# A change to a kernel

A Trainium2 kernel in raw Bass. Each change is traced through the code before it is run; then its result is given, and at the end why.

## The inputs

The reference program's inputs, by name, type and shape:

~~~text
L0_attn_X: float32 [1, 2048, 256]
L0_attn_ln_g: float32 [256]
L0_attn_ln_b: float32 [256]
L0_attn_Wq: float32 [256, 256]
L0_attn_bq: float32 [256]
L0_attn_Wk: float32 [256, 256]
L0_attn_bk: float32 [256]
L0_attn_Wv: float32 [256, 256]
L0_attn_bv: float32 [256]
L0_attn_Wo: float32 [256, 256]
L0_attn_bo: float32 [256]
L0_ffn_SU_ug: float32 [256]
L0_ffn_SU_dp: float32 [1024]
L0_ffn_Wscale_ug: float32 [2048]
L0_ffn_Wscale_dp: float32 [256]
L0_ffn_W_up: float32 [1024, 256]
L0_ffn_W_gate: float32 [1024, 256]
L0_ffn_W_down: float32 [256, 1024]
~~~

## The kernel

This version passes the check below. Parts that the changes do not touch are left out, as marked.

~~~python
import concourse.bass as bass
from concourse import mybir
from contextlib import ExitStack
SEQ, D, HEADS, INTER = 2048, 256, 16, 1024
P = 128
DH = D // HEADS
TILES = SEQ // P
BW = 512
BLOCKS = SEQ // BW
TPB = BW // P
DC = D // P
IC = INTER // P
HG = 4
GROUPS = HEADS // HG
EPS = 1e-5
NEG = -1.0e30
LOWEST = -3.0e38
Q_SLOTS = (0, 0, 0, 1, 1, 2)
K_SLOTS = (0, 1, 2, 0, 1, 0)
ROWS = len(Q_SLOTS) * DH
MROWS = 3
NSLOT = 2 + BLOCKS - 1
PRING = 4
AVLAG = 2
C_G, C_B, C_BQ, C_BK, C_SUG, C_SDP, C_WUG, C_WDP = 0, 2, 4, 6, 8, 10, 18, 34
NCOLS = 36
LEAD = 10
MAX_TILES = ([10], [11, 12, 13], [14, 15], list(range(LEAD)))
def max_jobs(i):
    full, rem = divmod(i, TPB)
    jobs = [("diag", (0, 1, 2, 3), i * P, P, 0)]
    per = BW // (rem * P) if rem else 0
    for h in range(0, HG, per) if rem else ():
        jobs.append(("part", tuple(range(h, h + per)), full * BW, rem * P, 1))
    for f in range(full):
        for h in range(HG):
            jobs.append(("part", (h,), f * BW, BW, 2 + f))
    return jobs
def tile_steps(i):
    steps = [("max", i, k) for k in range(len(max_jobs(i)))]
    if i % TPB == TPB - 1:
        steps.append(("rowmax", i // TPB))
    return steps
def group_steps(last):
    steps, waiting = [], []
    pend_T, pend_norm = None, None
    for b in range(BLOCKS):
        work = []
        for i in MAX_TILES[b]:
# ... lines 50 to 57 left out
            work += more
        units = TPB * (b + 1)
        tail = 0
        if b == BLOCKS - 1 and not last:
            tail = len(tile_steps(LEAD - 1)) + len(tile_steps(LEAD - 2))
        body = len(work) - tail
        at = 0
        for j in range(units):
            steps.append(("exp", b, j))
            upto = body * (j + 1) // units
            steps += work[at:upto]
            at = upto
# ... lines 70 to 91 left out
def first_steps():
    steps, pend = [], None
    for i in range(LEAD):
        steps += tile_steps(i)
        if pend is not None:
            steps.append(("rowmaxT", pend))
            pend = None
        if i % TPB == TPB - 1:
            pend = i // TPB
    return steps
FIRST = first_steps()
FIRST_MAX = sum(s[0] == "max" for s in FIRST)
FIRST_RM = sum(s[0] == "rowmax" for s in FIRST)
GROUP_MAX = sum(len(max_jobs(i)) for i in range(TILES))
GROUP_UNITS = sum(TPB * (b + 1) for b in range(BLOCKS))
assert GROUP_MAX % 2 == 0 and GROUP_UNITS % PRING == 0
def unit_no(b, j):
    return sum(TPB * (x + 1) for x in range(b)) + j
def diag_no(b, j):
    return TPB * b + (j - TPB * b) + 1
def build(nc, X, ln_g, ln_b, Wq, bq, Wk, bk, Wv, bv, Wo, bo, SU_ug, SU_dp, Ws_ug, Ws_dp,
          W_up, W_gate, W_down, had, out):
    f32, bf16, f32r = mybir.dt.float32, mybir.dt.bfloat16, mybir.dt.float32r
    ALU = mybir.AluOpType
    ACT = mybir.ActivationFunctionType
    AX = mybir.AxisListType
# ... lines 118 to 120 left out
    with ctx:
        sem_of = {}
        def sem(name):
            sem_of[name] = ctx.enter_context(nc.semaphore(name))
            return sem_of[name]
        size = {f32: 4, f32r: 4, bf16: 2}
        top = [(nc.sbuf_base + 63) // 64 * 64]
        def area(nbytes):
            at = top[0]
            top[0] += (nbytes + 63) // 64 * 64
            return at
        def put(name, shape, dt, at=None):
            n = size[dt]
            for s in shape[1:]:
                n *= s
            if at is None:
                at = area(n)
            return nc.alloc_sbuf_tensor_at(name, shape, dt, offset=at), at + n
        def sb(name, shape, dt):
            return put(name, shape, dt)[0]
# ... lines 141 to 164 left out
        QA, _ = put("QA", [P, 2, HG, SEQ], bf16, a_ops)
        KA, _ = put("KA", [P, 2, HG, SEQ], bf16, a_ops + 2 * HG * SEQ * 2)
        a_v = area(TILES * D * 4)
        V, _ = put("V", [P, TILES, D], f32, a_v)
        a_vg = area(TILES * HG * 32 * 4)
        VG, _ = put("VG", [P, TILES, HG, 32], f32, a_vg)
        a_pr = area(PRING * HG * BW * 4)
        PR, _ = put("PR", [P, PRING, HG, BW], f32, a_pr)
# ... lines 173 to 175 left out
        O, _ = put("O", [P, TILES, D], f32, a_o)
        WUG = sb("WUG", [P, 2 * IC * D], f32)
        WD = sb("WD", [P, IC * D], f32)
# ... lines 179 to 188 left out
        WT, _ = put("WT", [P, DC, 2 * INTER], f32, a_pr)
        WDx, _ = put("WDx", [P, DC, INTER], f32, a_pr + 16384)
        WDT, _ = put("WDT", [P, IC, D], f32, a_pr)
# ... lines 192 to 201 left out
        UGl, n = put("UGl", [P, DC, 2 * INTER], f32r, n)
        Dh, n = put("Dh", [P, IC, D], f32r, a_v)
        Dl, n = put("Dl", [P, IC, D], f32r, n)
        OTh, n = put("OTh", [P, DC, BW], f32r, a_vg)
        OTl, n = put("OTl", [P, DC, BW], f32r, n)
# ... lines 207 to 214 left out
        psS = ctx.enter_context(nc.psum_tensor("psS", [P, 2, BW], f32))
        psT = ctx.enter_context(nc.psum_tensor("psT", [P, 4, BW], f32))
        psA = ctx.enter_context(nc.psum_tensor("psA", [P, BW], f32))
        psM = ctx.enter_context(nc.psum_tensor("psM", [P, BW], f32))
        psMb = psM[:, :].bitcast(bf16)
        scr = nc.dram_tensor("scr", (2, 3, D, SEQ), bf16, kind="Internal").ap()
# ... lines 221 to 241 left out
        mrows_in = [sem(f"mrows_in{i}") for i in range(2)]
        scores, probs, masked, av_done, av_out = (sem(n) for n in
            ("scores", "probs", "masked", "av_done", "av_out"))
        avT_done, recip_ready, norm_done = sem("avT_done"), sem("recip_ready"), sem("norm_done")
        xre_in, wo_in, xb_ready, wsplit_hi, wsplit = (sem(n) for n in
            ("xre_in", "wo_in", "xb_ready", "wsplit_hi", "wsplit"))
        oT, oT_hi, oT_split, o_proj, x1_ready = (sem(n) for n in
            ("oT", "oT_hi", "oT_split", "o_proj", "x1_ready"))
        var2, rstd2, xh2_ready, x2T, x2_hi, x2_split = (sem(n) for n in
            ("var2", "rstd2", "xh2_ready", "x2T", "x2_hi", "x2_split"))
        ug_mm, silu_ready, h_ready, h_hi, h_split, down_k, y_ready, y_out = (sem(n) for n in
            ("ug_mm", "silu_ready", "h_ready", "h_hi", "h_split", "down_k", "y_ready", "y_out"))
        block = ctx.enter_context(nc.Block())
        def at(t, par, *rest):
            v = t[rest[0], ds(par, 1), rest[1], rest[2]]
            return v.rearrange("p a n -> p (a n)")
        QK_ROUNDS = [(b, w, half) for b in range(BLOCKS) for w in range(2) for half in range(DC)]
        def down_bank(t):
            return (psS[:, 0, 0:D], psS[:, 1, 0:D], psA[:, 0:D], psM[:, 0:D])[t]
        @block.sync
        def _(sp):
            x_t = X.rearrange("a (t p) f -> p (a t) f", p=P)
            for b in range(BLOCKS):
                sp.dma_start(xin[:, b * TPB:(b + 1) * TPB, :],
                             x_t[:, b * TPB:(b + 1) * TPB, :]).then_inc(x_in[b], 16)
                if b == 0:
                    for c, v in ((C_G, ln_g), (C_B, ln_b), (C_BQ, bq), (C_BK, bk), (C_SUG, SU_ug),
                                 (C_SDP, SU_dp), (C_WUG, Ws_ug), (C_WDP, Ws_dp)):
                        v = v.rearrange("(c p) -> c p", p=P)
                        sp.dma_start(rows[c:c + v.shape[0], :], v).then_inc(rows_in, 16)
            for w, src in enumerate((Wq, Wk, Wv)):
                sp.dma_start(wa_raw[:, w, :, :], src.rearrange("(c p) n -> p c n", p=P)).then_inc(wa_in, 16)
            for dst, src in ((bv_all, bv), (bo_all, bo)):
                sp.dma_start(dst[:, :], src.rearrange("(a n) -> a n", a=1).to_broadcast([P, D]))\
                  .then_inc(bias_in, 16)
            sp.dma_start(hadp[:, :], had).then_inc(had_in, 16)
            for n, src in enumerate((W_up, W_gate)):
                sp.dma_start(wug_raw[:, n * IC:(n + 1) * IC, :],
                             src.rearrange("(t o) f -> o t f", o=P)).then_inc(wffn_in, 16)
            sp.dma_start(wd_raw, W_down.rearrange("(c o) i -> o c i", o=P)).then_inc(wffn_in, 16)
            for r, (b, w, half) in enumerate(QK_ROUNDS):
                sp.wait_ge(parts_ready, r + 1)
                sp.dma_start(scr[w, :, half * P:(half + 1) * P, b * BW:(b + 1) * BW]
                             .rearrange("s f n -> f s n"), parts[:, r % 3, :, :]).then_inc(scr_out[r % 3], 16)
            for i in range(3):
                sp.wait_ge(scr_out[i], 16 * len(QK_ROUNDS[i::3]))
            def load_group(g):
                for w, (dst, slots) in enumerate(((QA, Q_SLOTS), (KA, K_SLOTS))):
                    for s, part in enumerate(slots):
                        src = scr[w, part, ds(g * (HG * DH), HG * DH), :].rearrange("(h d) n -> d h n", d=DH)
                        sp.dma_start(dst[s * DH:(s + 1) * DH, ds(g % 2, 1), :, :]
                                     .rearrange("d a h n -> d (a h) n"), src).then_inc(ops_in, 16)
            def store_max(g, b, n):
                sp.wait_ge(mrows_ready, n + 1)
                for h in range(HG):
                    dst = QA[ROWS:ROWS + MROWS, ds(g % 2, 1), h, b * BW:(b + 1) * BW]\
                        .rearrange("m a (t q) -> m (a t) q", t=TPB)
                    sp.dma_start(dst, mrows[h * MROWS * TPB:(h + 1) * MROWS * TPB, b % 2, :])\
                      .then_inc(mrows_in[b % 2], 16)
            load_group(0)
            for s in FIRST:
                if s[0] == "rowmaxT":
                    store_max(0, s[1], s[1])
            def group(g, last):
                if not last:
                    sp.wait_ge(av_done, g * GROUP_UNITS)
                    sp.wait_ge(ops_in, (g + 1) * (16 * 12))
                    load_group(g + 1)
                n = 0
                for s in group_steps(last):
                    if s[0] == "rowmaxT":
                        nxt = s[1] * TPB + TPB - 1 < LEAD
                        store_max(g + 1 if nxt else g, s[1], g * BLOCKS + FIRST_RM + n)
                        n += 1
            with sp.Fori(0, GROUPS - 1) as g:
                group(g, False)
            group(GROUPS - 1, True)
            sp.wait_ge(av_done, GROUPS * GROUP_UNITS)
            sp.dma_start(X1[:, :, :], x_t).then_inc(xre_in, 16)
            sp.dma_start(wo_raw[:, :, :], Wo.rearrange("(c p) n -> p c n", p=P)).then_inc(wo_in, 16)
            out_t = out.rearrange("a (t p) f -> p (a t) f", p=P)
            with sp.Fori(0, BLOCKS) as b:
                sp.wait_ge(y_ready, b * TPB + TPB)
                sp.dma_start(out_t[:, ds(b * TPB, TPB), :], yst[:, :, :]).then_inc(y_out, 16)
            sp.wait_ge(y_out, 16 * BLOCKS)
        @block.gpsimd
        def _(pool):
            chain = [0]
            def link(ins):
                chain[0] += 1
                ins.then_inc(pool_link, 1)
                pool.wait_ge(pool_link, chain[0])
            nc.gpsimd.memset(halves[:, :], -0.5).then_inc(halves_ready, 1)
            nc.gpsimd.memset(identf[:, :], 0.0)
# ... lines 336 to 345 left out
            def power(n):
                pool.wait_ge(var_ready, n + 1)
                nc.gpsimd.tensor_tensor(out=rstd[:, n, :], in0=var_eps[:, n, :], in1=halves[:, :],
                                        op=ALU.pow).then_inc(rstd_ready, 1)
            pool.wait_ge(wa_in, 48)
            link(nc.gpsimd.tensor_copy(WAh[:, :, :, :], wa_raw[:, :, :, :]))
            link(nc.gpsimd.tensor_tensor(out=WAl[:, :, :, :], in0=wa_raw[:, :, :, :],
# ... lines 353 to 355 left out
            power(1)
            pool.wait_ge(rstd_ready, 2)
            nc.gpsimd.memset(KA[ROWS:ROWS + MROWS, :, :, :], 1.0).then_inc(consts_ready, 1)
            pool.wait_ge(consts_ready, 5)
            pool.wait_ge(had_in, 16)
            nc.gpsimd.tensor_scalar(hadm[:, :], hadp[:, :], -1.0, None, ALU.mult).then_inc(hadm_ready, 1)
            for r in range(len(QK_ROUNDS)):
                pool.wait_ge(rest_ready, r + 1)
                link(nc.gpsimd.tensor_copy(parts[:, r % 3, 1, :], part_rest[:, r % 2, :]))
                nc.gpsimd.tensor_tensor(out=parts[:, r % 3, 2, :], in0=part_rest[:, r % 2, :],
                                        in1=parts[:, r % 3, 1, :], op=ALU.subtract).then_inc(parts_ready, 1)
            pool.wait_ge(wffn_in, 48)
            pool.wait_ge(cols_ready, 1)
            for c in range(DC):
                link(nc.gpsimd.tensor_scalar(wd_raw[:, c, :], wd_raw[:, c, :], cols[:, C_WDP + c:C_WDP + c + 1],
# ... lines 371 to 383 left out
            def load_vg(g, c):
                src = V[:, c * TPB:(c + 1) * TPB, ds(g * (HG * DH), HG * DH)]\
                    .rearrange("p t (h d) -> p t h d", d=DH)
                nc.gpsimd.tensor_copy(VG[:, c * TPB:(c + 1) * TPB, :, 0:DH], src).then_inc(vg_ready, 1)
            pool.wait_ge(v_ready, TILES // 2)
            pool.wait_ge(v_proj, TILES // 2)
            for c in range(BLOCKS):
                load_vg(0, c)
            def split_max(b, n):
                pool.wait_ge(rowmax_ready, n + 1)
                if not (isinstance(n, int) and n < 2):
                    pool.wait_ge(mrowsT, n - 1)
                pool.sem_inc(pool_waited, 1)
                k = b % 2
                part = [mparts[:, k, :, m, :] for m in range(MROWS)]
# ... lines 399 to 401 left out
                for i, (o, a, minus) in enumerate(steps):
                    if minus is None:
                        ins = nc.gpsimd.tensor_copy(o, a)
                    else:
                        ins = nc.gpsimd.tensor_tensor(out=o, in0=a, in1=minus, op=ALU.subtract)
                    if i < 3:
                        ins.then_inc(pool_link, 1)
                        pool.wait_ge(pool_link, n * 3 + chain[0] + i + 1)
                        pool.sem_inc(pool_waited, 1)
                    else:
                        ins.then_inc(mparts_ready, 1)
            for s in FIRST:
                if s[0] == "rowmax":
                    split_max(s[1], s[1])
            def group(g, last):
                n = 0
                units = g * GROUP_UNITS
                for s in group_steps(last):
                    if s[0] == "rowmax":
                        split_max(s[1], g * BLOCKS + FIRST_RM + n)
                        n += 1
                    elif s[0] == "exp" and s[2] >= TPB * s[1]:
                        _, b, j = s
                        u = unit_no(b, j)
                        off = (j - TPB * b) * P
                        pool.wait_ge(probs, (units + u) * 2 + 2)
                        pool.sem_inc(pool_waited, 1)
                        v = PR[:, u % PRING, :, off:off + P]
                        nc.gpsimd.affine_select(out=v, in_=v, compare_op=ALU.is_ge, fill=0.0, base=0,
                                                pattern=[[0, HG], [1, P]], channel_multiplier=-1)\
                            .then_inc(masked, 1)
                    elif s[0] == "av" and s[1] == BLOCKS - 1 and s[2] % TPB == TPB - 1 and not last:
                        pool.wait_ge(av_done, units + unit_no(s[1], s[2]) + 1)
                        pool.sem_inc(pool_waited, 1)
                        load_vg(g + 1, s[2] // TPB)
            with pool.Fori(0, GROUPS - 1) as g:
                group(g, False)
            group(GROUPS - 1, True)
            pool.wait_ge(xre_in, 16)
            for b in range(BLOCKS):
                v = X1[:, b * TPB:(b + 1) * TPB, :]
                nc.gpsimd.tensor_tensor(out=v, in0=v, in1=bo_all[:, :].unsqueeze(1).to_broadcast([P, TPB, D]),
                                        op=ALU.add).then_inc(xb_ready, 1)
            for b in range(BLOCKS):
                k = b * TPB
                pool.wait_ge(var2, b + 1)
                nc.gpsimd.tensor_tensor(out=rstd[:, 0, k:k + TPB], in0=var_eps[:, 0, k:k + TPB],
                                        in1=halves[:, k:k + TPB], op=ALU.pow).then_inc(rstd2, 1)
        @block.scalar
        def _(act):
            act.wait_ge(cols_ready, 1)
            def norm_x(b):
                for c in range(DC):
                    n = b * DC + c
                    act.wait_ge(xT, n + 1)
                    if n >= 2:
                        act.wait_ge(xsplit, n - 1)
                    nc.scalar.activation(xnf[:, n % 2, :], psS[:, n % 2, :], ACT.Identity,
                                         bias=cols[:, C_B + c:C_B + c + 1],
                                         scale=cols[:, C_G + c:C_G + c + 1]).then_inc(xnf_ready, 1)
# ... lines 462 to 501 left out
            def max_rows(b, n, before):
                act.wait_ge(mrowsT, n + 1)
                act.wait_ge(mrows_in[b % 2], before * (16 * HG))
                nc.scalar.activation(mrows[:, b % 2, :], psMb[0:MROWS * HG * TPB, 0:P], ACT.Copy)\
                    .then_inc(mrows_ready, 1)
# ... lines 507 to 509 left out
            def group(g, last):
                units = g * GROUP_UNITS
                n = 0
                for s in group_steps(last):
                    if s[0] == "rowmaxT":
                        max_rows(s[1], g * BLOCKS + FIRST_RM + n, g * (BLOCKS // 2) + (FIRST_RM + n) // 2)
                        n += 1
                    elif s[0] == "exp":
                        _, b, j = s
                        u = unit_no(b, j)
                        off = max(j - TPB * b, 0) * P
                        for pair in range(2):
                            act.wait_ge(scores, (units + u) * 2 + pair + 1)
                            if pair == 0:
                                act.wait_ge(av_done, units + u + first_free(g, u))
                            nc.scalar.activation(PR[:, u % PRING, 2 * pair:2 * pair + 2, off:BW],
                                                 psT[:, 2 * pair:2 * pair + 2, off:BW], ACT.Exp,
                                                 scale=float(DH) ** -0.5).then_inc(probs, 1)
                    elif s[0] == "avout":
                        b = s[1]
                        act.wait_ge(av_done, units + unit_no(b, TPB * (b + 1) - 1) + 1)
                        if b >= 2:
                            act.wait_ge(avT_done, g * BLOCKS + b - 1)
                        else:
                            act.wait_ge(avT_done, g * BLOCKS)
                        nc.scalar.activation(avT[:, b % 2, :], psA[:, :], ACT.Copy).then_inc(av_out, 1)
            def first_free(g, u):
                return 1 - PRING if u >= PRING else -u
            with act.Fori(0, GROUPS - 1) as g:
                group(g, False)
            group(GROUPS - 1, True)
            act.wait_ge(av_done, GROUPS * GROUP_UNITS)
            act.wait_ge(wo_in, 16)
            nc.scalar.activation(Woh[:, :, :], wo_raw[:, :, :], ACT.Copy).then_inc(wsplit_hi, 1)
            def hi_from_psum(full, done, n, dst, bank):
                act.wait_ge(full, n + 1)
                nc.scalar.activation(dst, bank, ACT.Copy).then_inc(done, 1)
            def split_big(k):
                if k < 2:
                    nc.scalar.activation(UGh[:, k, :], wug[:, k, :], ACT.Copy).then_inc(wsplit_hi, 1)
                else:
                    nc.scalar.activation(Dh[:, :, :], wd, ACT.Copy).then_inc(wsplit_hi, 1)
            def attn_out(b):
                for c in range(DC):
                    n = b * DC + c
                    act.wait_ge(oT, n + 1)
                    if b >= 1:
                        act.wait_ge(o_proj, 2 * b)
                    nc.scalar.activation(OTh[:, c, :], psS[:, c, :], ACT.Copy).then_inc(oT_hi, 1)
            def norm2(b):
                for c in range(DC):
                    n = b * DC + c
                    act.wait_ge(x2T, n + 1)
                    nc.scalar.activation(X2h[:, c, b * BW:(b + 1) * BW], psT[:, 2 + c, :], ACT.Copy)\
                        .then_inc(x2_hi, 1)
# ... lines 565 to 569 left out
                    norm2(b - 1)
            norm2(BLOCKS - 1)
            with act.Fori(0, BLOCKS) as b:
                for k in range(IC):
                    act.wait_ge(ug_mm, b * IC + k + 1)
                    if k >= 2:
                        act.wait_ge(h_ready, b * IC + k - 1)
                    else:
                        act.wait_ge(h_ready, b * IC + 0)
                    nc.scalar.activation(sg[:, k % 2, :], psT[:, 2 * (k % 2), :], ACT.Silu,
                                         scale=cols[:, C_WUG + IC + k:C_WUG + IC + k + 1])\
                        .then_inc(silu_ready, 1)
                    act.wait_ge(h_ready, b * IC + k + 1)
                    if k >= 4:
                        act.wait_ge(down_k, b * IC + k - 3)
                    else:
                        act.wait_ge(down_k, b * IC)
                    nc.scalar.activation(Hh[:, k % 4, :], hf[:, k % 2, :], ACT.Copy).then_inc(h_hi, 1)
        @block.vector
        def _(dve):
            chain = [0]
            def link(ins):
                chain[0] += 1
                ins.then_inc(dve_link, 1)
                dve.wait_ge(dve_link, chain[0])
            for b in range(BLOCKS):
                dve.wait_ge(x_in[b], 16)
# ... lines 597 to 614 left out
            def scale_x(b):
                for t in range(b * TPB, (b + 1) * TPB):
                    nc.vector.tensor_scalar(xin[:, t, :], xin[:, t, :], lnscale[:, t:t + 1],
                                            lnshift[:, t:t + 1], ALU.mult, ALU.add).then_inc(xh_ready, 1)
            def split_x(b):
                for c in range(DC):
                    n = b * DC + c
                    dve.wait_ge(xnf_ready, n + 1)
                    if b >= 2:
                        dve.wait_ge(v_proj, 2 * (b - 1))
                    link(nc.vector.tensor_copy(XTh[:, b % 2, c, :], xnf[:, n % 2, :]))
                    nc.vector.tensor_tensor(out=XTl[:, b % 2, c, :], in0=xnf[:, n % 2, :],
                                            in1=XTh[:, b % 2, c, :].bitcast(f32),
                                            op=ALU.subtract).then_inc(xsplit, 1)
# ... lines 629 to 654 left out
            def reduce_bank(i, k, n, bank):
                _, heads, _, width, slot = max_jobs(i)[k]
                dve.wait_ge(max_scores, n + 1)
                nc.vector.tensor_reduce(pmax[:, (i // TPB) % 2, i % TPB, heads[0]:heads[-1] + 1, slot],
                                        psS[:, bank, 0:len(heads) * width]
                                        .rearrange("p (h n) -> p h n", n=width),
                                        axis=AX.X, op=ALU.max).then_inc(max_done, 1)
            def block_max(b, banks, n):
                dve.wait_ge(max_done, banks)
                if not (isinstance(n, int) and n < 2):
                    dve.wait_ge(mparts_ready, n - 1)
                nc.vector.tensor_reduce(negmax[:, b % 2, :].rearrange("p (h t) -> p t h", t=TPB),
                                        pmax[:, b % 2, :, :, 0:2 + b],
                                        axis=AX.X, op=ALU.max, negate=True).then_inc(rowmax_ready, 1)
# ... lines 669 to 675 left out
            def group(g, last):
                n = m = 0
                for s in group_steps(last):
                    if s[0] == "max":
                        reduce_bank(s[1], s[2], g * GROUP_MAX + FIRST_MAX + n, (FIRST_MAX + n) % 2)
                        n += 1
                    elif s[0] == "rowmax":
                        block_max(s[1], g * GROUP_MAX + FIRST_MAX + n, g * BLOCKS + FIRST_RM + m)
                        m += 1
                    elif s[0] == "norm":
                        b = s[1]
                        dve.wait_ge(avT_done, g * BLOCKS + b + 1)
                        v = psM[:, :].rearrange("p (t h n) -> p t h n", t=TPB, h=HG)
                        nc.vector.reciprocal(recip[:, b % 2, :].rearrange("p (t h) -> p t h", t=TPB),
                                             v[:, :, :, DH]).then_inc(recip_ready, 1)
                        dve.wait_ge(recip_ready, g * BLOCKS + b + 1)
                        o = O[:, b * TPB:(b + 1) * TPB, ds(g * (HG * DH), HG * DH)]\
                            .rearrange("p t (h d) -> p t h d", d=DH)
                        r = recip[:, b % 2, :].rearrange("p (t h) -> p t h", t=TPB)\
                            .unsqueeze(3).to_broadcast([P, TPB, HG, DH])
                        nc.vector.tensor_tensor(out=o, in0=v[:, :, :, 0:DH], in1=r,
                                                op=ALU.mult).then_inc(norm_done, 1)
            with dve.Fori(0, GROUPS - 1) as g:
                group(g, False)
            group(GROUPS - 1, True)
            dve.wait_ge(wsplit_hi, 1)
            nc.vector.tensor_tensor(out=Wol[:, :, :], in0=wo_raw[:, :, :], in1=Woh[:, :, :].bitcast(f32),
                                    op=ALU.subtract).then_inc(wsplit, 1)
            def split_big(k):
                dve.wait_ge(wsplit_hi, k + 2)
                if k < 2:
                    nc.vector.tensor_tensor(out=UGl[:, k, :], in0=wug[:, k, :], in1=UGh[:, k, :].bitcast(f32),
                                            op=ALU.subtract).then_inc(wsplit, 1)
                else:
                    nc.vector.tensor_tensor(out=Dl[:, :, :], in0=wd, in1=Dh[:, :, :].bitcast(f32),
                                            op=ALU.subtract).then_inc(wsplit, 1)
            def attn_out(b):
                for c in range(DC):
                    dve.wait_ge(oT_hi, b * DC + c + 1)
                    nc.vector.tensor_tensor(out=OTl[:, c, :], in0=psS[:, c, :], in1=OTh[:, c, :].bitcast(f32),
                                            op=ALU.subtract).then_inc(oT_split, 1)
# ... lines 717 to 749 left out
            def split_x2(b):
                for c in range(DC):
                    dve.wait_ge(x2_hi, b * DC + c + 1)
                    v = slice(b * BW, (b + 1) * BW)
                    nc.vector.tensor_tensor(out=X2l[:, c, v], in0=psT[:, 2 + c, :],
                                            in1=X2h[:, c, v].bitcast(f32),
                                            op=ALU.subtract).then_inc(x2_split, 1)
# ... lines 757 to 763 left out
                    split_x2(b - 1)
            split_x2(BLOCKS - 1)
            with dve.Fori(0, BLOCKS) as b:
                for k in range(IC):
                    dve.wait_ge(silu_ready, b * IC + k + 1)
                    if k >= 2:
                        dve.wait_ge(h_hi, b * IC + k - 1)
                    else:
                        dve.wait_ge(h_hi, b * IC)
                    nc.vector.scalar_tensor_tensor(out=hf[:, k % 2, :], in0=psT[:, 2 * (k % 2) + 1, :],
                                                   scalar=cols[:, C_WUG + k:C_WUG + k + 1],
                                                   in1=sg[:, k % 2, :], op0=ALU.mult,
                                                   op1=ALU.mult).then_inc(h_ready, 1)
                    dve.wait_ge(h_hi, b * IC + k + 1)
                    nc.vector.tensor_tensor(out=Hl[:, k % 4, :], in0=hf[:, k % 2, :],
                                            in1=Hh[:, k % 4, :].bitcast(f32),
                                            op=ALU.subtract).then_inc(h_split, 1)
                dve.wait_ge(y_out, b * 16)
                dve.wait_ge(down_k, b * IC + IC)
                for t in range(TPB):
                    nc.vector.tensor_tensor(out=yst[:, t, :], in0=down_bank(t),
                                            in1=X1[:, ds(b * TPB + t, 1), :].rearrange("p a n -> p (a n)"),
                                            op=ALU.add).then_inc(y_ready, 1)
        @block.tensor
        def _(pe):
            pe.wait_ge(consts_ready, 2)
            pe.wait_ge(rows_in, 16 * 8)
            nc.tensor.transpose(psM[:, 0:NCOLS], rows[:, :], identf[0:NCOLS, 0:NCOLS]).then_inc(rowsT, 1)
            def transpose_x(b):
                pe.wait_ge(xh_ready, TPB * (b + 1))
                for c in range(DC):
                    n = b * DC + c
                    if n >= 2:
                        pe.wait_ge(xnf_ready, n - 1)
                    for t in range(TPB):
                        last = nc.tensor.transpose(psS[:, n % 2, t * P:(t + 1) * P],
                                                   xin[:, b * TPB + t, c * P:(c + 1) * P], identf[:, :])
                    last.then_inc(xT, 1)
            def hilo(bank, lh, ll, rh, rl):
                n = len(lh)
                for c in range(n):
                    for m, (a, x) in enumerate(((lh[c], rh[c]), (lh[c], rl[c]), (ll[c], rh[c]))):
                        last = nc.tensor.matmul(bank, a, x, start=(c == 0 and m == 0),
                                                stop=(c == n - 1 and m == 2))
                return last
# ... lines 809 to 839 left out
            def bank_free(n):
                if n >= 4:
                    pe.wait_ge(prep_evac, n - 3)
# ... lines 843 to 878 left out
            def max_bank(i, k, n, bank, par):
# ... lines 880 to 884 left out
                for m, h in enumerate(heads):
                    last = nc.tensor.matmul(psS[:, bank, m * width:(m + 1) * width],
                                            at(QA, par, slice(0, ROWS), h, slice(i * P, (i + 1) * P)),
                                            at(KA, par, slice(0, ROWS), h, slice(k0, k0 + width)),
                                            start=(kind != "diag"),
                                            stop=(kind != "diag" or m == len(heads) - 1))
                last.then_inc(max_scores, 1)
            def max_rows(b, n, norms):
                pe.wait_ge(mparts_ready, n + 1)
                pe.wait_ge(norm_done, norms)
                if not (isinstance(n, int) and n < 1):
                    pe.wait_ge(mrows_ready, n)
                pe.sem_inc(pe_waited, 1)
                nc.tensor.transpose(psMb[0:MROWS * HG * TPB, 0:P],
                                    mparts[:, b % 2, :, :, :].rearrange("p h m t -> p (h m t)"),
                                    identb[:, :]).then_inc(mrowsT, 1)
# ... lines 901 to 910 left out
            def group(g, last):
                units = g * GROUP_UNITS
                par, nxt = pe.snap(g % 2) if not last else g % 2, None
                if not last:
                    nxt = pe.snap((g + 1) % 2)
                n = m = norms = 0
                waited = False
                for s in group_steps(last):
                    if s[0] == "max":
# ... lines 920 to 923 left out
                        max_bank(s[1], s[2], g * GROUP_MAX + FIRST_MAX + n, (FIRST_MAX + n) % 2,
                                 nxt if ahead else par)
                        n += 1
                    elif s[0] == "rowmaxT":
                        max_rows(s[1], g * BLOCKS + FIRST_RM + m, g * BLOCKS + norms)
                        m += 1
                    elif s[0] == "exp":
                        _, b, j = s
                        u = unit_no(b, j)
                        off = max(j - TPB * b, 0) * P
                        if j == 0:
                            pe.wait_ge(mrows_in[b % 2], (g * (BLOCKS // 2) + b // 2 + 1) * (16 * HG))
                        for h in range(HG):
                            if h % 2 == 0:
                                pe.wait_ge(probs, (units + u) * 2 + h // 2 - 1 if u or h
                                           else units * 2)
                            last_mm = nc.tensor.matmul(
                                psT[:, h, off:BW],
                                at(KA, par, slice(0, ROWS + MROWS), h, slice(j * P, (j + 1) * P)),
                                at(QA, par, slice(0, ROWS + MROWS), h, slice(b * BW + off, (b + 1) * BW)),
                                start=True, stop=True)
                            if h % 2 == 1:
                                last_mm.then_inc(scores, 1)
                    elif s[0] == "av":
                        _, b, j = s
                        u = unit_no(b, j)
                        off = max(j - TPB * b, 0) * P
                        if j >= TPB * b:
                            pe.wait_ge(masked, g * TILES + diag_no(b, j))
                        else:
                            pe.wait_ge(probs, (units + u) * 2 + 2)
                        if j == 0:
                            pe.wait_ge(av_out, g * BLOCKS + b)
                        if j == TPB * b:
                            pe.wait_ge(vg_ready, g * BLOCKS + b + 1)
                        for h in range(HG):
                            last_mm = nc.tensor.matmul(psA[32 * h:32 * h + 32, off:BW], VG[:, j, h, :],
                                                       PR[:, u % PRING, h, off:BW],
                                                       start=(j == 0), stop=(j == TPB * (b + 1) - 1))
                        last_mm.then_inc(av_done, 1)
                    elif s[0] == "norm":
                        b = s[1]
                        pe.wait_ge(av_out, g * BLOCKS + b + 1)
                        pe.wait_ge(norm_done, g * BLOCKS + norms)
                        pe.wait_ge(mrows_ready, g * BLOCKS + FIRST_RM + m)
                        for t in range(TPB):
                            last_mm = nc.tensor.transpose(psM[:, t * P:(t + 1) * P],
                                                          avT[:, b % 2, t * P:(t + 1) * P], identf[:, :])
                        last_mm.then_inc(avT_done, 1)
                        norms += 1
            with pe.Fori(0, GROUPS - 1) as g:
                group(g, False)
            group(GROUPS - 1, True)
            pe.wait_ge(norm_done, GROUPS * BLOCKS)
            pe.wait_ge(max_done, FIRST_MAX + GROUP_MAX * GROUPS - FIRST_MAX)
            def transpose_x2(b):
                pe.wait_ge(xh2_ready, b + 1)
                for c in range(DC):
                    if b >= 1:
                        pe.wait_ge(x2_split, DC * (b - 1) + c + 1)
                    for t in range(TPB):
                        last = nc.tensor.transpose(psT[:, 2 + c, t * P:(t + 1) * P],
                                                   xh2[:, b % 2, t, c * P:(c + 1) * P], identf[:, :])
                    last.then_inc(x2T, 1)
            pe.wait_ge(probs, GROUPS * GROUP_UNITS * 2)
            for b in range(BLOCKS):
                for c in range(DC):
                    if b >= 1:
                        pe.wait_ge(oT_split, DC * (b - 1) + c + 1)
                    for t in range(TPB):
                        last = nc.tensor.transpose(psS[:, c, t * P:(t + 1) * P],
# ... lines 995 to 1011 left out
            pe.wait_ge(wsplit, 4)
            with pe.Fori(0, BLOCKS) as b:
                def down(k):
                    pe.wait_ge(h_split, b * IC + k + 1)
                    for t in range(TPB):
                        if k == 0:
                            pe.wait_ge(y_ready, b * TPB)
                        sl = slice(t * P, (t + 1) * P)
                        for m, (a, x) in enumerate(((Hh, Dh), (Hh, Dl), (Hl, Dh))):
                            last = nc.tensor.matmul(down_bank(t), a[:, k % 4, sl], x[:, k, :],
                                                    start=(k == 0 and m == 0),
                                                    stop=(k == IC - 1 and m == 2))
                    last.then_inc(down_k, 1)
                for k in range(IC):
                    if k >= 2:
                        pe.wait_ge(h_ready, b * IC + k - 1)
                    else:
                        pe.wait_ge(h_ready, b * IC)
                    for which in range(2):
                        f = slice((1 - which) * INTER + k * P, (1 - which) * INTER + (k + 1) * P)
                        xs = ds(b * BW, BW)
                        last = hilo(psT[:, 2 * (k % 2) + which, :],
                                    [UGh[:, c, f] for c in range(DC)], [UGl[:, c, f] for c in range(DC)],
                                    [X2h[:, c, xs] for c in range(DC)], [X2l[:, c, xs] for c in range(DC)])
                    last.then_inc(ug_mm, 1)
                    if k >= 2:
                        down(k - 2)
                down(IC - 2)
                down(IC - 1)
_INS = ["L0_attn_X", "L0_attn_ln_g", "L0_attn_ln_b", "L0_attn_Wq", "L0_attn_bq", "L0_attn_Wk",
        "L0_attn_bk", "L0_attn_Wv", "L0_attn_bv", "L0_attn_Wo", "L0_attn_bo", "L0_ffn_SU_ug",
        "L0_ffn_SU_dp", "L0_ffn_Wscale_ug", "L0_ffn_Wscale_dp", "L0_ffn_W_up", "L0_ffn_W_gate",
        "L0_ffn_W_down"]
def kernel(**inputs):
# ... lines 1046 to 1050 left out
    for name in _INS:
        a = np.ascontiguousarray(inputs[name])
        arrays[name] = a
        args.append(nc.dram_tensor(name, a.shape, mybir.dt.from_np(a.dtype), kind="ExternalInput").ap())
# ... lines 1055 to 1058 left out
    args.append(nc.dram_tensor("had", (P, P), mybir.dt.float32, kind="ExternalInput").ap())
    args.append(nc.dram_tensor("out", (1, SEQ, D), mybir.dt.float32, kind="ExternalOutput").ap())
# ... lines 1061 to 1064 left out
~~~

## The check

Each version is built for the chip and then run in the instruction-level simulator with its race detector on. The run must end, and the outputs must be finite and agree with the reference within bounds. A version can fail by a data race, a semaphore race, a deadlock, NaN or inf, wrong values, a read of memory that it has not written, or a refusal by the build. The simulator fills memory that was never written with NaN and refuses most reads of bytes that still belong to an earlier tile.

## Change 1, to the kernel above

~~~diff
--- before.py
+++ after.py
@@ -13,6 +13,7 @@
 HG = 4
 GROUPS = HEADS // HG
 EPS = 1e-5
+START = 1
 NEG = -1.0e30
 LOWEST = -3.0e38
 Q_SLOTS = (0, 0, 0, 1, 1, 2)
@@ -260,6 +261,7 @@
             return (psS[:, 0, 0:D], psS[:, 1, 0:D], psA[:, 0:D], psM[:, 0:D])[t]
         @block.sync
         def _(sp):
+            sp.sem_inc(y_out, START)
             x_t = X.rearrange("a (t p) f -> p (a t) f", p=P)
             for b in range(BLOCKS):
                 sp.dma_start(xin[:, b * TPB:(b + 1) * TPB, :],
@@ -304,7 +306,7 @@
                     store_max(0, s[1], s[1])
             def group(g, last):
                 if not last:
-                    sp.wait_ge(av_done, g * GROUP_UNITS)
+                    sp.wait_ge(av_done, g * GROUP_UNITS + START)
                     sp.wait_ge(ops_in, (g + 1) * (16 * 12))
                     load_group(g + 1)
                 n = 0
@@ -316,14 +318,14 @@
             with sp.Fori(0, GROUPS - 1) as g:
                 group(g, False)
             group(GROUPS - 1, True)
-            sp.wait_ge(av_done, GROUPS * GROUP_UNITS)
+            sp.wait_ge(av_done, GROUPS * GROUP_UNITS + START)
             sp.dma_start(X1[:, :, :], x_t).then_inc(xre_in, 16)
             sp.dma_start(wo_raw[:, :, :], Wo.rearrange("(c p) n -> p c n", p=P)).then_inc(wo_in, 16)
             out_t = out.rearrange("a (t p) f -> p (a t) f", p=P)
             with sp.Fori(0, BLOCKS) as b:
-                sp.wait_ge(y_ready, b * TPB + TPB)
+                sp.wait_ge(y_ready, b * TPB + TPB + START)
                 sp.dma_start(out_t[:, ds(b * TPB, TPB), :], yst[:, :, :]).then_inc(y_out, 16)
-            sp.wait_ge(y_out, 16 * BLOCKS)
+            sp.wait_ge(y_out, 16 * BLOCKS + START)
         @block.gpsimd
         def _(pool):
             chain = [0]
@@ -424,14 +426,14 @@
                         _, b, j = s
                         u = unit_no(b, j)
                         off = (j - TPB * b) * P
-                        pool.wait_ge(probs, (units + u) * 2 + 2)
+                        pool.wait_ge(probs, (units + u) * 2 + 2 + START)
                         pool.sem_inc(pool_waited, 1)
                         v = PR[:, u % PRING, :, off:off + P]
                         nc.gpsimd.affine_select(out=v, in_=v, compare_op=ALU.is_ge, fill=0.0, base=0,
                                                 pattern=[[0, HG], [1, P]], channel_multiplier=-1)\
                             .then_inc(masked, 1)
                     elif s[0] == "av" and s[1] == BLOCKS - 1 and s[2] % TPB == TPB - 1 and not last:
-                        pool.wait_ge(av_done, units + unit_no(s[1], s[2]) + 1)
+                        pool.wait_ge(av_done, units + unit_no(s[1], s[2]) + 1 + START)
                         pool.sem_inc(pool_waited, 1)
                         load_vg(g + 1, s[2] // TPB)
             with pool.Fori(0, GROUPS - 1) as g:
@@ -449,6 +451,8 @@
                                         in1=halves[:, k:k + TPB], op=ALU.pow).then_inc(rstd2, 1)
         @block.scalar
         def _(act):
+            for s in (probs, av_out, h_hi):
+                act.sem_inc(s, START)
             act.wait_ge(cols_ready, 1)
             def norm_x(b):
                 for c in range(DC):
@@ -521,24 +525,24 @@
                         for pair in range(2):
                             act.wait_ge(scores, (units + u) * 2 + pair + 1)
                             if pair == 0:
-                                act.wait_ge(av_done, units + u + first_free(g, u))
+                                act.wait_ge(av_done, units + u + first_free(g, u) + START)
                             nc.scalar.activation(PR[:, u % PRING, 2 * pair:2 * pair + 2, off:BW],
                                                  psT[:, 2 * pair:2 * pair + 2, off:BW], ACT.Exp,
                                                  scale=float(DH) ** -0.5).then_inc(probs, 1)
                     elif s[0] == "avout":
                         b = s[1]
-                        act.wait_ge(av_done, units + unit_no(b, TPB * (b + 1) - 1) + 1)
+                        act.wait_ge(av_done, units + unit_no(b, TPB * (b + 1) - 1) + 1 + START)
                         if b >= 2:
-                            act.wait_ge(avT_done, g * BLOCKS + b - 1)
+                            act.wait_ge(avT_done, g * BLOCKS + b - 1 + START)
                         else:
-                            act.wait_ge(avT_done, g * BLOCKS)
+                            act.wait_ge(avT_done, g * BLOCKS + START)
                         nc.scalar.activation(avT[:, b % 2, :], psA[:, :], ACT.Copy).then_inc(av_out, 1)
             def first_free(g, u):
                 return 1 - PRING if u >= PRING else -u
             with act.Fori(0, GROUPS - 1) as g:
                 group(g, False)
             group(GROUPS - 1, True)
-            act.wait_ge(av_done, GROUPS * GROUP_UNITS)
+            act.wait_ge(av_done, GROUPS * GROUP_UNITS + START)
             act.wait_ge(wo_in, 16)
             nc.scalar.activation(Woh[:, :, :], wo_raw[:, :, :], ACT.Copy).then_inc(wsplit_hi, 1)
             def hi_from_psum(full, done, n, dst, bank):
@@ -573,20 +577,22 @@
                 for k in range(IC):
                     act.wait_ge(ug_mm, b * IC + k + 1)
                     if k >= 2:
-                        act.wait_ge(h_ready, b * IC + k - 1)
+                        act.wait_ge(h_ready, b * IC + k - 1 + START)
                     else:
-                        act.wait_ge(h_ready, b * IC + 0)
+                        act.wait_ge(h_ready, b * IC + START)
                     nc.scalar.activation(sg[:, k % 2, :], psT[:, 2 * (k % 2), :], ACT.Silu,
                                          scale=cols[:, C_WUG + IC + k:C_WUG + IC + k + 1])\
                         .then_inc(silu_ready, 1)
-                    act.wait_ge(h_ready, b * IC + k + 1)
+                    act.wait_ge(h_ready, b * IC + k + 1 + START)
                     if k >= 4:
-                        act.wait_ge(down_k, b * IC + k - 3)
+                        act.wait_ge(down_k, b * IC + k - 3 + START)
                     else:
-                        act.wait_ge(down_k, b * IC)
+                        act.wait_ge(down_k, b * IC + START)
                     nc.scalar.activation(Hh[:, k % 4, :], hf[:, k % 2, :], ACT.Copy).then_inc(h_hi, 1)
         @block.vector
         def _(dve):
+            for s in (norm_done, h_ready, y_ready):
+                dve.sem_inc(s, START)
             chain = [0]
             def link(ins):
                 chain[0] += 1
@@ -684,7 +690,7 @@
                         m += 1
                     elif s[0] == "norm":
                         b = s[1]
-                        dve.wait_ge(avT_done, g * BLOCKS + b + 1)
+                        dve.wait_ge(avT_done, g * BLOCKS + b + 1 + START)
                         v = psM[:, :].rearrange("p (t h n) -> p t h n", t=TPB, h=HG)
                         nc.vector.reciprocal(recip[:, b % 2, :].rearrange("p (t h) -> p t h", t=TPB),
                                              v[:, :, :, DH]).then_inc(recip_ready, 1)
@@ -767,25 +773,27 @@
                 for k in range(IC):
                     dve.wait_ge(silu_ready, b * IC + k + 1)
                     if k >= 2:
-                        dve.wait_ge(h_hi, b * IC + k - 1)
+                        dve.wait_ge(h_hi, b * IC + k - 1 + START)
                     else:
-                        dve.wait_ge(h_hi, b * IC)
+                        dve.wait_ge(h_hi, b * IC + START)
                     nc.vector.scalar_tensor_tensor(out=hf[:, k % 2, :], in0=psT[:, 2 * (k % 2) + 1, :],
                                                    scalar=cols[:, C_WUG + k:C_WUG + k + 1],
                                                    in1=sg[:, k % 2, :], op0=ALU.mult,
                                                    op1=ALU.mult).then_inc(h_ready, 1)
-                    dve.wait_ge(h_hi, b * IC + k + 1)
+                    dve.wait_ge(h_hi, b * IC + k + 1 + START)
                     nc.vector.tensor_tensor(out=Hl[:, k % 4, :], in0=hf[:, k % 2, :],
                                             in1=Hh[:, k % 4, :].bitcast(f32),
                                             op=ALU.subtract).then_inc(h_split, 1)
-                dve.wait_ge(y_out, b * 16)
-                dve.wait_ge(down_k, b * IC + IC)
+                dve.wait_ge(y_out, b * 16 + START)
+                dve.wait_ge(down_k, b * IC + IC + START)
                 for t in range(TPB):
                     nc.vector.tensor_tensor(out=yst[:, t, :], in0=down_bank(t),
                                             in1=X1[:, ds(b * TPB + t, 1), :].rearrange("p a n -> p (a n)"),
                                             op=ALU.add).then_inc(y_ready, 1)
         @block.tensor
         def _(pe):
+            for s in (av_done, avT_done, down_k):
+                pe.sem_inc(s, START)
             pe.wait_ge(consts_ready, 2)
             pe.wait_ge(rows_in, 16 * 8)
             nc.tensor.transpose(psM[:, 0:NCOLS], rows[:, :], identf[0:NCOLS, 0:NCOLS]).then_inc(rowsT, 1)
@@ -891,7 +899,7 @@
                 last.then_inc(max_scores, 1)
             def max_rows(b, n, norms):
                 pe.wait_ge(mparts_ready, n + 1)
-                pe.wait_ge(norm_done, norms)
+                pe.wait_ge(norm_done, norms + START)
                 if not (isinstance(n, int) and n < 1):
                     pe.wait_ge(mrows_ready, n)
                 pe.sem_inc(pe_waited, 1)
@@ -935,8 +943,7 @@
                             pe.wait_ge(mrows_in[b % 2], (g * (BLOCKS // 2) + b // 2 + 1) * (16 * HG))
                         for h in range(HG):
                             if h % 2 == 0:
-                                pe.wait_ge(probs, (units + u) * 2 + h // 2 - 1 if u or h
-                                           else units * 2)
+                                pe.wait_ge(probs, (units + u) * 2 + START + (h // 2 - 1 if u or h else 0))
                             last_mm = nc.tensor.matmul(
                                 psT[:, h, off:BW],
                                 at(KA, par, slice(0, ROWS + MROWS), h, slice(j * P, (j + 1) * P)),
@@ -951,9 +958,9 @@
                         if j >= TPB * b:
                             pe.wait_ge(masked, g * TILES + diag_no(b, j))
                         else:
-                            pe.wait_ge(probs, (units + u) * 2 + 2)
+                            pe.wait_ge(probs, (units + u) * 2 + 2 + START)
                         if j == 0:
-                            pe.wait_ge(av_out, g * BLOCKS + b)
+                            pe.wait_ge(av_out, g * BLOCKS + b + START)
                         if j == TPB * b:
                             pe.wait_ge(vg_ready, g * BLOCKS + b + 1)
                         for h in range(HG):
@@ -963,8 +970,8 @@
                         last_mm.then_inc(av_done, 1)
                     elif s[0] == "norm":
                         b = s[1]
-                        pe.wait_ge(av_out, g * BLOCKS + b + 1)
-                        pe.wait_ge(norm_done, g * BLOCKS + norms)
+                        pe.wait_ge(av_out, g * BLOCKS + b + 1 + START)
+                        pe.wait_ge(norm_done, g * BLOCKS + norms + START)
                         pe.wait_ge(mrows_ready, g * BLOCKS + FIRST_RM + m)
                         for t in range(TPB):
                             last_mm = nc.tensor.transpose(psM[:, t * P:(t + 1) * P],
@@ -974,7 +981,7 @@
             with pe.Fori(0, GROUPS - 1) as g:
                 group(g, False)
             group(GROUPS - 1, True)
-            pe.wait_ge(norm_done, GROUPS * BLOCKS)
+            pe.wait_ge(norm_done, GROUPS * BLOCKS + START)
             pe.wait_ge(max_done, FIRST_MAX + GROUP_MAX * GROUPS - FIRST_MAX)
             def transpose_x2(b):
                 pe.wait_ge(xh2_ready, b + 1)
@@ -985,7 +992,7 @@
                         last = nc.tensor.transpose(psT[:, 2 + c, t * P:(t + 1) * P],
                                                    xh2[:, b % 2, t, c * P:(c + 1) * P], identf[:, :])
                     last.then_inc(x2T, 1)
-            pe.wait_ge(probs, GROUPS * GROUP_UNITS * 2)
+            pe.wait_ge(probs, GROUPS * GROUP_UNITS * 2 + START)
             for b in range(BLOCKS):
                 for c in range(DC):
                     if b >= 1:
@@ -1015,7 +1022,7 @@
                     pe.wait_ge(h_split, b * IC + k + 1)
                     for t in range(TPB):
                         if k == 0:
-                            pe.wait_ge(y_ready, b * TPB)
+                            pe.wait_ge(y_ready, b * TPB + START)
                         sl = slice(t * P, (t + 1) * P)
                         for m, (a, x) in enumerate(((Hh, Dh), (Hh, Dl), (Hl, Dh))):
                             last = nc.tensor.matmul(down_bank(t), a[:, k % 4, sl], x[:, k, :],
@@ -1024,9 +1031,9 @@
                     last.then_inc(down_k, 1)
                 for k in range(IC):
                     if k >= 2:
-                        pe.wait_ge(h_ready, b * IC + k - 1)
+                        pe.wait_ge(h_ready, b * IC + k - 1 + START)
                     else:
-                        pe.wait_ge(h_ready, b * IC)
+                        pe.wait_ge(h_ready, b * IC + START)
                     for which in range(2):
                         f = slice((1 - which) * INTER + k * P, (1 - which) * INTER + (k + 1) * P)
                         xs = ds(b * BW, BW)
~~~

### Trace

1. The hunks in order, without judgement.
- Constant `START = 1`.
- SP: `sp.sem_inc(y_out, START)` first; SP waits on `av_done` (two), `y_ready`, `y_out` raised by 1.
- Pool: the `probs` wait before `affine_select` and the `av_done` wait before `load_vg` raised by 1.
- ACT: `sem_inc` of `probs`, `av_out`, `h_hi` first; waits on `av_done` (three), `avT_done` (two), `h_ready` (three), `down_k` (two) raised.
- DVE: `sem_inc` of `norm_done`, `h_ready`, `y_ready` first; waits on `avT_done`, `h_hi` (three), `y_out`, `down_k` raised.
- PE: `sem_inc` of `av_done`, `avT_done`, `down_k` first; waits on `norm_done` (three), `probs` (three), `av_out` (two), `y_ready`, `h_ready` (two) raised. The `probs` expression in `exp` is regrouped.
No buffer, bank, shape or data operand changes.

2. Ten semaphores get an offset: `y_out`, `probs`, `av_out`, `h_hi`, `norm_done`, `h_ready`, `y_ready`, `av_done`, `avT_done`, `down_k`. Is each offset added once? Each `for s in (...)` sits at the top of its engine body, outside `Fori`, so it runs once. The new local `s` does not disturb later code: each printed `group` binds its own `s` by `for s in group_steps(last)`. The form `sem_inc(sem, n)` already appears as `pool.sem_inc(pool_waited, 1)` and `pe.sem_inc(pe_waited, 1)`, so the call takes these arguments on an engine.

3. Is any printed wait on one of the ten left at its old value? A missed one would be weak by one and could release a buffer early.
- `av_done`: SP `g * GROUP_UNITS + START` and the final one; Pool; ACT `exp`, `avout` and final. All raised.
- `probs`: Pool diagonal, PE `exp`, PE `av`, PE final. All raised.
- `av_out`: PE `av` with j = 0 and PE `norm`. Both raised.
- `avT_done`: two branches of ACT `avout`, DVE `norm`. All raised.
- `norm_done`: `max_rows`, `norm`, final. All raised.
- `h_ready`: three on ACT, two on PE. `h_hi`: three on DVE. `down_k`: two on ACT, one on DVE. `y_ready`: SP and `down`. `y_out`: DVE and SP. All raised.
Left-out regions in `residual`, `norm2`, `group` and `max_bank` could hold another wait; none is printed, and no guess is made.

4. Is the opposite slip present, a raised wait on a semaphore without an offset? Nearby waits on `recip_ready`, `mrows_ready`, `mrows_in`, `masked`, `vg_ready`, `scores`, `ug_mm`, `silu_ready` and `h_split` stay unshifted, and none of these has a new increment. `max_rows` raises only `norm_done`; its `mparts_ready` and `mrows_ready` lines are unchanged. That closes.

5. The regrouped `probs` wait: `(units + u) * 2 + START + (h // 2 - 1 if u or h else 0)`.
- Group 0, u = 0, h = 0: old 0, new 1, met by ACT's opening increment.
- u = 0, h = 2: old 0 + 1 - 1 = 0, new 1.
- u = 1, h = 0: old 1, new 2: offset plus the first pair's exp of unit 0, which frees `psT` banks 0 and 1.
- u = 1, h = 2: old 2, new 3.
- Group 3, u = 39, h = 2, units = 120: old 318, new 319.
The parentheses keep the conditional on the small term only, so each target is exactly the old one plus 1.

6. The `PR` ring, with `PRING` = 4. At u < 4, `first_free` gives -u, so the wait is units + 1. At u = 4 it is units + 4 - 3 + 1 = units + 2: offset plus one AV unit beyond the group base, which frees slot 0. At u = 39 in group 3: 120 + 39 - 3 + 1 = 157, or 156 AV units. The same units as before are required. Final `av_done`: 160 + 1, and PE supplies 1 + 160.

7. Can the first waits deadlock? `max_rows` in the first phase now needs `norm_done` at `norms + START`; its printed body is clear, its first-phase call is among the left-out lines. DVE adds 1 before its first `x_in` wait, so a zero baseline becomes 1 without depending on PE. ACT's `avout` with g = 0, b = 0 needs `avT_done` 1, given by PE at entry. PE's `av` with j = 0, b = 0 needs `av_out` 1, given by ACT at entry. No opening increment stands behind a wait, so no new cycle forms.

8. FFN loop, b = 0. k = 0: PE and ACT wait `h_ready` 1 and DVE waits `h_hi` 1, all from opening increments. DVE then raises `h_ready` to 2, which ACT's second wait (0 + 0 + 1 + 1 = 2) needs. `h_hi` goes to 2, which DVE needs. k = 4: ACT needs `down_k` 0 + 4 - 3 + 1 = 2, i.e. `down(0)` finished with ring slot 0. b = 3, k = 7: `h_ready` 24 + 8 + 1 = 33, the total after 32 products. DVE's final `down_k` is 24 + 8 + 1 = 33, PE's full total. `y_ready` on SP ends at 12 + 4 + 1 = 17, equal to 1 + 16 adds.

9. Can the opening increment stand in for a data increment? A sequencer-only increment may fire before earlier engine work completes, which the Trainium skill's PSUM page warns of for a trailing nop. Here it precedes all work and signals none. Each of the nine compute semaphores is raised by the engine that also makes its later increments, and those come from instructions dispatched afterwards. The count 1 + n can therefore be reached only after n completions.

10. `y_out` is the mixed one: SP adds 1, then DMAs add 16. The Trainium skill's DMA page asks that a DMA semaphore be 0 at first DMA use and be waited on in multiples of 16; this use departs from that. Does the count still work? DVE at b = 0 waits 1, available from SP's opening line. The first store follows `y_ready` 5, which follows that wait. At b = 1 the wait is 17: the opening 1 plus all 16 of the first store, while a partial store reaches at most 16. The second store waits for `y_ready` 9, whose adds follow DVE's wait for 17, so two stores never fill one another's count. The end wait is 65 = 1 + 64. No early release and no ambiguous meeting follow; whether the builder enforces the advice is not shown in the printed lines.

11. Weighing. All printed waits on the ten semaphores move together by 1, opening increments are unconditional, and data orderings are identical. The riskiest change is the odd offset on `y_out`, closed for ordering by `dve.wait_ge(y_out, b * 16 + START)` before each group of `yst` writes. Remaining doubt is a builder or detector objection to the mixed DMA semaphore, or an unseen wait. A pass is forecast.

Verdict before the run: it passes the check (chance of passing: 77 in 100).

### Result

The version passed the check.

## Why change 1 passed

A near version failed with a data race:

~~~text
PsumBankConflict: PSUM bank conflict (core 0): PE WRITE(psT) and the earlier Activation READ(psT) both use PSUM bank 2, partitions 0-31, and nothing orders them: the earlier instruction is Activation instruction #55 and engine PE is only synchronized with Activation instructions through #53.
Prior Instruction I-1529 : ACT Activation wait:S[av_done]>=R[Activation_tmp_1526] out=[dt.float32@PR_76_set:[[8192, 128], [1, 1024]]] in=[dt.float32@psT_set:[[2048, 128], [1, 1024]], 0, 0.25, 0] func=ActivationFunctionType.Exp  update:S[probs]++1
[cut]
~~~

From that version to this one:

~~~diff
--- before.py
+++ after.py
@@ -580,5 +580,5 @@
                         act.wait_ge(h_ready, b * IC + k - 1 + START)
                     else:
-                        act.wait_ge(h_ready, b * IC + 0 + START)
+                        act.wait_ge(h_ready, b * IC + START)
                     nc.scalar.activation(sg[:, k % 2, :], psT[:, 2 * (k % 2), :], ACT.Silu,
                                          scale=cols[:, C_WUG + IC + k:C_WUG + IC + k + 1])\
@@ -944,6 +944,5 @@
                         for h in range(HG):
                             if h % 2 == 0:
-                                pe.wait_ge(probs, (units + u) * 2 + h // 2 - 1 if u or h
-                                           else units * 2 + START)
+                                pe.wait_ge(probs, (units + u) * 2 + START + (h // 2 - 1 if u or h else 0))
                             last_mm = nc.tensor.matmul(
                                 psT[:, h, off:BW],
~~~

The easiest place to break was the conditional target of PE's `probs` wait in `exp`. The passing line is `pe.wait_ge(probs, (units + u) * 2 + START + (h // 2 - 1 if u or h else 0))`: `START` stands outside the conditional, so both branches carry it.

The near version wrote `(units + u) * 2 + h // 2 - 1 if u or h else units * 2 + START`. The conditional splits the whole sum, so only u = 0, h = 0 got the offset. At g = 0, u = 1, h = 0 its target was 1, which ACT's opening `act.sem_inc(s, START)` alone meets. The right target is 2: the offset plus one finished exp.

The message agrees. `psS` takes two banks and `psT` four, so bank 2 is likely `psT[:, 0, ...]`, the h = 0 write. The read is a 1024-wide Exp from the start of `psT`, pair 0, likely of unit 0. PE was synchronized only through Activation #53, and the read is #55.

The deciding rule comes from the code: a constant added to a semaphore must be added to every target on it. The Trainium skill's PSUM page adds that a TensorE write and a ScalarE read in one bank and quadrant must be kept apart.

The trace in hindsight. The forecast was right. Step 5 decided it: its recount gives 1, 1, 2, 3 for u = 0 and 1 and 319 for u = 39, each the old target plus 1, and it names the parentheses that the near version lacked. Step 11 ranked `y_out` as riskiest, while the near version's fault lay in the `probs` wait that step 5 had closed.

The result settles that the builder and detector accept the offset on `y_out`, and that no left-out wait, left open in steps 3 and 7, trips the check. It does not settle the Trainium skill's advice that a DMA semaphore be 0 at first DMA use: not run on a chip.

To carry over. When semaphores are given a nonzero start, recompute every wait target on them in each branch of a Python conditional expression, since `a + b if c else d + START` leaves the first branch without the offset.
